# A change to a kernel

A Trainium2 kernel in Tile for eight cores. Each change is traced through the code before it is run; then its result is given, and at the end why.

## The inputs

From the reference program:

~~~python
kernel_name = 'mk_cond_resid_d4_seqx_r4_8c1319'
~~~

The reference program's inputs, by name, type and shape, before any split over the cores:

~~~text
x: bfloat16 [4, 512, 512]
fside_BxSx1_0: bfloat16 [4, 512, 1]
cond_2048: bfloat16 [4, 512]
L1_cond_W_emb: bfloat16 [512, 1024]
L1_cond_b_emb: bfloat16 [1024]
L1_cond_g_norm: bfloat16 [512]
L1_cond_W_qkv: bfloat16 [512, 1536]
L1_cond_g_q: bfloat16 [32]
L1_cond_g_k: bfloat16 [32]
L1_cond_W_out: bfloat16 [512, 512]
L2_cond_W_ih: bfloat16 [512, 1536]
L2_cond_W_hh: bfloat16 [512, 1536]
L2_cond_b_ih: bfloat16 [1536]
L2_cond_b_hh: bfloat16 [1536]
L3_cond_ada_w: bfloat16 [512, 3072]
L3_cond_ada_b: bfloat16 [3072]
L3_cond_qkv_w: bfloat16 [512, 6144]
L3_cond_qkv_b: bfloat16 [6144]
L3_cond_out_w: bfloat16 [2048, 512]
L3_cond_out_b: bfloat16 [512]
L3_cond_ffn_w1: bfloat16 [512, 2048]
L3_cond_ffn_b1: bfloat16 [2048]
L3_cond_ffn_w2: bfloat16 [2048, 512]
L3_cond_ffn_b2: bfloat16 [512]
~~~

## The kernel

This version passes the check below. Parts that the changes do not touch are left out, as marked.

~~~python
import numpy as np
import ml_dtypes
import concourse.bass as bass
import concourse.tile as tile
from concourse import mybir
from concourse.replica_groups import get_hbm_peer
from concourse.libnrt import PhysicalAddress, logical_to_physical_core_id
from concourse.kernels.custom_comms.operand import DstId, remote_transfer, get_peer_info
BF = mybir.dt.bfloat16
F32 = mybir.dt.float32
I32 = mybir.dt.int32
ALU = mybir.AluOpType
ACTF = mybir.ActivationFunctionType
AX = mybir.AxisListType
ds = bass.ds
KTOP = 5120
NIT = 7
GTOL = 2.0 ** -5
def input_shard_spec():
    b = ("core_a", "core_b")
    return {
        "x": (b, None, None),
        "fside_BxSx1_0": (b, None, None),
        "cond_2048": (b, None),
    }
def kernel(tc, ins, outs):
    nc = tc.nc
    out = outs[0]
    I = ins
    G = [list(range(8))]
    V, S, P, T, SP = nc.vector, nc.scalar, nc.gpsimd, nc.tensor, nc.sync
    mm = T.matmul
    pid = nc.partition_id()
    half = pid % 2
    with tc.sbuf_pool(name="sb", bufs=1) as sb, tc.psum_pool(name="psp", bufs=8) as psp, \
# ... lines 36 to 38 left out
        def st(shape, dt, name):
            return sb.tile(shape, dt, name=name)
        def ste(shape, dt, name):
            return ep.tile(shape, dt, name=name)
        def ps(dt=F32, n=512):
            return psp.tile([128, n], dt, name="ps", tag="ps")
        carr = [st([128, 4], BF, f"carr{k}") for k in range(NIT)]
        xnO = st([128, 2, 4, 128], BF, "xnO")
        yrc = st([128, 1024], BF, "yrc")
        oR = st([128, 2, 256], BF, "oR")
        with tc.collective(replica_groups=G, shared_outs=[c[:] for c in carr] + [xnO[:], yrc[:], oR[:]],
                           sems=NIT + 4) as cc:
            def pair(sem, src, dst):
                for arm in tc.SwitchCoreId([mybir.EngineType.Pool], n=128):
                    hp = get_hbm_peer(arm.pa)
                    cc.remote_dma_fused([remote_transfer(
                        dst_ids=[DstId(rid=hp.peer_routing_id, pnc=hp.peer_pid)], dma_engine_mask=hp.peer_dma_mask,
                        remote_sem=sem.sem, src=src, dst=dst)])
                cc.wait_inc(sem, 16, acquire=[dst])
            eps = st([128, 1], F32, "eps")
# ... lines 59 to 62 left out
            S.activation(out=dumm[:, 0:1], in_=eps[:], func=ACTF.Exp)
            xt = ste([128, 4, 512], BF, "xt")
            vecA = ste([8, 128], BF, "vecA")
            vecB = ste([128, 128], BF, "vecB")
            own0, oth0 = half * 256, 256 - half * 256
            fs = I["fside_BxSx1_0"]
            SP.dma_start(out=xt[:, 0, :], in_=I["x"][0, ds(own0, 128), :])
            S.dma_start(out=vecA[0:2, :], in_=fs[0, ds(own0, 256), 0].rearrange("(a p) -> a p", p=128))
            SP.dma_start(out=xt[:, 1, :], in_=I["x"][0, ds(own0 + 128, 128), :])
            S.dma_start(out=vecA[2:4, :], in_=fs[0, ds(oth0, 256), 0].rearrange("(a p) -> a p", p=128))
            S.dma_start(out=vecA[4:8, :], in_=I["cond_2048"][0, :].rearrange("(a p) -> a p", p=128))
            for j in range(2):
                SP.dma_start(out=xt[:, 2 + j, :], in_=I["x"][0, ds(oth0 + j * 128, 128), :])
            identd = nc.inline_tensor(np.eye(128, dtype=np.float32), name="identf")
            identf = st([128, 128], F32, "identfs")
            S.dma_start(out=identf[:], in_=identd[:, :])
            condb = ste([128, 512], BF, "condb")
            SP.dma_start(out=condb[:], in_=I["cond_2048"][0:1, :].to_broadcast([128, 512]))
            probj = nc.inline_tensor(np.concatenate([
                2.0 ** (-3 - 0.5 * np.arange(2, 33)),
                2.0 ** (-3 + 0.25) * np.append(2.0 ** (-0.5 * np.arange(2, 32)) - 2.0 ** (-0.5 * np.arange(3, 33)), 2.0 ** -16.0),
                np.arange(1, 64)]).astype(np.float32)[None], name="probj")
            pcst = ste([128, 125], F32, "pcst")
            SP.dma_start(out=pcst[:], in_=probj[:, :].to_broadcast([128, 125]))
            V.memset(vecB[:], 0.0)
            R = {"fs0": 0, "fs1": 2, "cond": 4}
            row = [0]
            def vrow(key, ap, n):
                SP.dma_start(out=vecB[row[0]:row[0] + n, :], in_=ap)
                R[key] = row[0] + 8
                row[0] += n
            def ldw(name, ap, kk, n, eng=SP, alloc=None):
                t = (alloc or ste)([128, kk, n], BF, name)
                eng.dma_start(out=t[:], in_=ap.rearrange("(k p) n -> p k n", p=128))
                return t
            ident = st([128, 128], BF, "ident")
            V.tensor_copy(out=ident[:], in_=identf[:])
            w_emb = ldw("w_emb", I["L1_cond_W_emb"], 4, 1024)
            w_qkv1 = ste([128, 4, 3, 256], BF, "w_qkv1")
            for i in range(3):
                SP.dma_start(out=w_qkv1[:, :, i, :],
                             in_=I["L1_cond_W_qkv"][:, ds(i * 512 + half * 256, 256)].rearrange("(k p) n -> p k n", p=128))
            for key, nm, n in (("b_emb", "L1_cond_b_emb", 8), ("g_norm", "L1_cond_g_norm", 4)):
                vrow(key, I[nm][:].rearrange("(a p) -> a p", p=128), n)
            for key, nm in (("g_q", "L1_cond_g_q"), ("g_k", "L1_cond_g_k")):
                for r in range(4):
                    SP.dma_start(out=vecB[row[0]:row[0] + 1, r * 32:(r + 1) * 32], in_=I[nm][:].unsqueeze(0))
                R[key] = row[0] + 8
                row[0] += 1
            for key, nm, n in (("b_ih", "L2_cond_b_ih", 12), ("b_hh", "L2_cond_b_hh", 12),
                               ("ada_b", "L3_cond_ada_b", 24), ("out_b", "L3_cond_out_b", 4),
                               ("ffn_b1", "L3_cond_ffn_b1", 16), ("ffn_b2", "L3_cond_ffn_b2", 4)):
                vrow(key, I[nm][:].rearrange("(a p) -> a p", p=128), n)
            for key, off in (("bq", 0), ("bk", 2048), ("bv", 4096)):
                vrow(key, I["L3_cond_qkv_b"][ds(off + half * 1024, 1024)].rearrange("(a p) -> a p", p=128), 8)
            assert row[0] <= 128
            hf = st([128, 1], F32, "hf")
            hfr = nc.inline_tensor(np.array([[0.0], [1.0]], np.float32), name="hfr")
            SP.dma_start(out=hf[:], in_=hfr[ds(half, 1), :].to_broadcast([128, 1]))
            w_out1 = ste([128, 4, 512], BF, "w_out1")
            for i, o in ((0, own0), (1, oth0)):
                SP.dma_start(out=w_out1[:, i * 2:i * 2 + 2, :],
                             in_=I["L1_cond_W_out"][ds(o, 256), :].rearrange("(k p) n -> p k n", p=128))
            w_ih = ldw("w_ih", I["L2_cond_W_ih"], 4, 1536, SP, st)
            w_hh = ldw("w_hh", I["L2_cond_W_hh"], 4, 1536, SP, st)
            ada_w = ldw("ada_w", I["L3_cond_ada_w"], 4, 3072, SP)
            onesf = st([128, 128], F32, "onesf")
            V.memset(onesf[:], 1.0)
            nhalfm = ste([128, 128], F32, "nhalfm")
            V.memset(nhalfm[:], -0.5)
            onesb = st([128, 128], BF, "onesb")
            V.memset(onesb[:], 1.0)
            onesn = st([128, 1], BF, "onesn")
            V.memset(onesn[:], 1.0 / 512)
            expo = st([128, 2], F32, "expo")
            V.memset(expo[:, 0:1], 0.637)
            V.memset(expo[:, 1:2], -0.5)
            def warm(n):
                p = ps()
                for _ in range(n):
                    tc.keep_in_program_order(mm(p[:, :], lhsT=onesb[:], rhs=w_qkv1[:, 0, 0:2, :], start=True, stop=True))
            vc = st([128, 136], F32, "vc")
            pv = ps(BF, 1024)
            T.transpose(pv[:, 0:8], vecA[:], ident[0:8, 0:8])
            V.tensor_copy(out=vc[:, 0:8], in_=pv[:, 0:8])
            def col(key, i=0, n=1):
                return vc[:, R[key] + i:R[key] + i + n]
            condT = st([128, 4], BF, "condT")
            V.tensor_copy(out=condT[:], in_=col("cond", 0, 4))
            rmax = ste([128, 4], F32, "rmax")
            e = ste([128, 4, 512], F32, "e")
# ... lines 154 to 157 left out
            for j in range(4):
                V.tensor_reduce(out=rmax[:, j:j + 1], in_=xt[:, j, :], axis=AX.X, op=ALU.max, negate=True)
                S.activation(out=e[:, j, :], in_=xt[:, j, :], func=ACTF.Exp, bias=rmax[:, j:j + 1], scale=1.0,
                             accum_out=rsum[:, j:j + 1])
            V.tensor_reduce(out=bnd[:, 1:2], in_=condb[:], axis=AX.X, op=ALU.max, apply_absolute_value=True)
            samp = ste([128, 4, 8], F32, "samp")
            for j in range(4):
                V.reciprocal(out=f[:, j:j + 1], in_=rsum[:, j:j + 1])
                V.scalar_tensor_tensor(out=f[:, j:j + 1], in0=f[:, j:j + 1],
                                       scalar=float(np.float32(1.0) / np.sqrt(np.float32(512))),
                                       in1=col("fs0", j), op0=ALU.mult, op1=ALU.mult)
                V.scalar_tensor_tensor(out=v[:, j, :], in0=e[:, j, :], scalar=f[:, j:j + 1], in1=condb[:],
                                       op0=ALU.mult, op1=ALU.mult)
# ... lines 171 to 181 left out
            for j in range(4):
                off = (half * 256 + j * 128) if j < 2 else (256 - half * 256 + (j - 2) * 128)
                P.affine_select(out=v[:, j, ds(off, 128)], in_=v[:, j, ds(off, 128)], pattern=[[-1, 128]],
                                compare_op=ALU.not_equal, fill=-3.0e38, base=0, channel_multiplier=1)
            gem = ste([128, 64, 32], BF, "gem")
            cq = ste([128, 64], BF, "cq")
            V.tensor_tensor(out=gem[:, 0:31, :], in0=samp[:].rearrange("p a b -> p (a b)").unsqueeze(1).to_broadcast([128, 31, 32]),
                            in1=probs[:, 0:31].unsqueeze(2).to_broadcast([128, 31, 32]), op=ALU.is_ge)
            with nc.allow_low_precision("small integer counts are exact in bf16"):
                V.tensor_reduce(out=cq[:, 0:31], in_=gem[:, 0:31, :], axis=AX.X, op=ALU.add)
# ... lines 192 to 200 left out
            ND = 960
            HALFA = (2048 - ND) * 64.0
            def count(t, nm):
                cD = ste([128, 1], F32, "cD" + nm)
                sA = ste([128, 1], F32, "sA" + nm)
                V.tensor_scalar(out=junk[:, 0:ND], in0=vf[:, 0:ND], scalar1=t, scalar2=0.0, op0=ALU.is_ge,
                                op1=ALU.add, accum_out=cD[:])
                S.activation(out=junk2[:, ND:2048], in_=vf[:, ND:2048], func=ACTF.Sign, bias=t, scale=-1.0, accum_out=sA[:])
                p = ps()
                mm(p[:, 0:1], lhsT=onesf[:], rhs=cD[:], start=True, stop=False)
                mm(p[:, 0:1], lhsT=nhalfm[:], rhs=sA[:], start=False, stop=True)
                return p[:, 0:1]
# ... lines 213 to 221 left out
            MG = 1.006
# ... lines 223 to 243 left out
            V.scalar_tensor_tensor(out=wv[:, 0:1792], in0=vf[:, 0:1792], scalar=hi[:], in1=vf[:, 0:1792],
                                   op0=ALU.is_lt, op1=ALU.mult)
            def matvec(w, kk, nchunk, rhs, name):
                p = ps()
                for m in range(nchunk):
                    for k in range(kk):
                        mm(p[:, m:m + 1], lhsT=w(k, m), rhs=rhs[:, k:k + 1], start=(k == 0), stop=(k == kk - 1))
                return p
# ... lines 252 to 262 left out
            DR = 3
# ... lines 264 to 322 left out
            def st_a(j):
                V.scalar_tensor_tensor(out=x0[:, j, :], in0=v[:, j, :], scalar=thr[:], in1=xt[:, j, :], op0=ALU.is_ge,
                                       op1=ALU.add)
                S.activation(out=junk[:, j * 512:(j + 1) * 512], in_=x0[:, j, :], func=ACTF.Square,
                             accum_out=ssq[:, j:j + 1])
                S.activation(out=rst[:, j:j + 1], in_=ssq[:, j:j + 1], func=ACTF.Sqrt, bias=eps[:], scale=1.0 / 512)
            def st_b(j):
# ... lines 330 to 332 left out
                for c in (2, 3, 0, 1):
                    T.transpose(p2[c // 2][:, c * 128:(c + 1) * 128], xn[:, j, c * 128:(c + 1) * 128], ident[:])
                for c in (2, 3, 0, 1):
                    p = p2[c // 2]
                    if c < 2 and j != 0:
                        V.tensor_scalar(out=xnT[:, j, c, :], in0=p[:, c * 128:(c + 1) * 128], scalar1=A1[:, c:c + 1],
                                        scalar2=ss1[:, 4 + c:5 + c], op0=ALU.mult, op1=ALU.add)
                    else:
                        S.activation(out=xnT[:, j, c, :], in_=p[:, c * 128:(c + 1) * 128], func=ACTF.Identity,
                                     scale=A1[:, c:c + 1], bias=ss1[:, 4 + c:5 + c])
            def st_c(j):
                sq = ep.tile([128, 512], BF, name="sq", bufs=2)
# ... lines 345 to 351 left out
                n_ = ep.tile([128, 16], F32, name="nrm", bufs=2)
                V.tensor_reduce(out=n_[:], in_=sq[:].rearrange("p (h d) -> p h d", d=32), axis=AX.X, op=ALU.add)
                S.activation(out=n_[:], in_=n_[:], func=ACTF.Sqrt, bias=eps[:], scale=1.0 / 32)
                if j == 2:
                    V.tensor_copy(out=Va[:, j, :, 0:32], in_=p[:, 0:256].rearrange("p (h d) -> p h d", d=32))
                else:
                    S.activation(out=Va[:, j, :, 0:32], in_=p[:, 0:256].rearrange("p (h d) -> p h d", d=32), func=ACTF.Copy)
                if j == 1:
                    S.activation(out=dumm[:, 0:1], in_=n_[:, 0:1], func=ACTF.Exp, scale=0.0)
                pkq[j], nrm[j] = pqk, n_
            def st_d(j):
                n_ = nrm.pop(j)
                p = pkq.pop(j)
                ri = ep.tile([128, 16], F32, name="nri", bufs=2)
                V.reciprocal(out=ri[:], in_=n_[:])
                kk = ep.tile([128, 256], BF, name="kk", bufs=2)
                V.tensor_tensor(out=kk[:].rearrange("p (h d) -> p h d", d=32), in0=p[:, 256:512].rearrange("p (h d) -> p h d", d=32),
                                in1=ri[:, 8:16].unsqueeze(2).to_broadcast([128, 8, 32]), op=ALU.mult)
                V.tensor_tensor(out=kq[j % 2][:].rearrange("p c (r x) -> p c r x", x=160)[:, :, :, 0:32],
                                in0=p[:, 0:256].rearrange("p (c r d) -> p c r d", c=2, d=32),
                                in1=ri[:, 0:8].rearrange("p (c r) -> p c r", c=2).unsqueeze(3).to_broadcast([128, 2, 4, 32]),
                                op=ALU.mult)
                nrm[j] = kk
            def st_e(j):
                kk = nrm.pop(j)
                p = ps(BF, 1024)
                for c in range(2):
                    T.transpose(p[:, c * 128:(c + 1) * 128], kk[:, c * 128:(c + 1) * 128], ident[:])
                S.activation(out=kT[:, :, j * 128:(j + 1) * 128], in_=p[:, 0:256].rearrange("p (c t) -> p c t", c=2),
                             func=ACTF.Copy, scale=col("g_k"))
                p = ps(BF, 1024)
                for c in range(2):
                    for r in range(4):
                        i = c * 4 + r
                        T.transpose(p[:, i * 128:(i + 1) * 128], kq[j % 2][:, c, r * 128:(r + 1) * 128], ident[:])
                V.tensor_scalar(out=qT[:, :, :, j * 128:(j + 1) * 128].rearrange("p r c t -> p c r t"),
                                in0=p[:].rearrange("p (c r t) -> p c r t", c=2, r=4), scalar1=gq[:], scalar2=None, op0=ALU.mult)
            for f_, j in ((st_a, 0), (st_a, 1), (st_b, 0), (st_a, 2), (st_a, 3), (st_b, 1), (st_c, 0), (st_b, 2), (st_d, 0), (st_c, 1),
                          (st_b, 3), (st_e, 0), (st_d, 1), (st_c, 2), (st_e, 1), (st_d, 2), (st_c, 3), (st_e, 2), (st_d, 3),
                          (st_e, 3)):
                f_((j + 2) % 4)
            for j in range(2):
                P.tensor_scalar(out=mk[:, j, :], in0=v[:, j, :], scalar1=thr[:], scalar2=None, op0=ALU.is_ge)
            o1 = ste([128, 2, 512], BF, "o1")
            oT = ste([128, 4, 256], BF, "oT")
            rec = st([128, 2, 16], F32, "rec")
            idL = ste([128, 128], BF, "idL")
            idH = ste([128, 128], BF, "idH")
            P.tensor_scalar(out=idH[:], in0=identf[:], scalar1=hf[:], scalar2=None, op0=ALU.mult)
            P.tensor_tensor(out=idL[:], in0=identf[:], in1=idH[:], op=ALU.subtract)
            def l1_s(u, j2):
                qs, h = 256 - (u // 8) * 256, u % 8
                c = h // 4
                if u not in pts:
                    pts[u] = ep.tile([128, 4, 256], BF, name="pt1", bufs=6)
                p = ps()
                for jj in range(2):
                    j = j2 * 2 + jj
                    mm(p[:, jj * 256:(jj + 1) * 256], lhsT=kT[:, c, j * 128:(j + 1) * 128],
                       rhs=qT[:, h % 4, c, qs:qs + 256], start=True, stop=True)
                S.activation(out=pts[u][:, j2 * 2:j2 * 2 + 2, :].rearrange("p a b -> p (a b)"), in_=p[:], func=ACTF.Exp)
            def l1_o(u, pt, p):
                for qb in range(2):
                    for j in range(4):
                        o = (qb * 4 + u % 4) * 33
                        mm(p[:, o:o + 33], lhsT=pt[:, j, qb * 128:(qb + 1) * 128], rhs=Va[:, j, u % 8, :],
                           start=(j == 0), stop=(j == 3))
            def l1_n(c, p):
                for qb in range(2):
                    pov = p[:, qb * 132:(qb + 1) * 132].rearrange("p (h d) -> p h d", d=33)
                    V.reciprocal(out=rec[:, qb, c * 4:c * 4 + 4], in_=pov[:, :, 32])
                    V.tensor_tensor(out=o1[:, qb, c * 128:(c + 1) * 128].rearrange("p (h d) -> p h d", d=32),
                                    in0=pov[:, :, 0:32],
                                    in1=rec[:, qb, c * 4:c * 4 + 4].unsqueeze(2).to_broadcast([128, 4, 32]), op=ALU.mult)
            def l1_t(c):
                p = ps(BF, 1024)
                for qb in range(2):
                    T.transpose(p[:, qb * 128:(qb + 1) * 128], o1[:, qb, c * 128:(c + 1) * 128], ident[:])
                V.tensor_copy(out=oT[:, c, :], in_=p[:, 0:256])
                if c == 1:
                    pair(cc.sems[NIT + 3], oT[:, 0:2, :], oR[:])
            pa_ = ps()
            ada = st([128, 24], F32, "ada")
            def ada_part(m0, m1):
                for m in range(m0, m1):
                    for k in range(4):
                        mm(pa_[:, m:m + 1], lhsT=ada_w[:, k, m * 128:(m + 1) * 128], rhs=condT[:, k:k + 1], start=(k == 0),
                           stop=(k == 3))
            pts = {}
            for u in range(4):
                l1_s(u, 1)
            l1_s(0, 0)
            po = None
            for u in range(16):
                if u < 15:
                    if u >= 3:
                        l1_s(u + 1, 1)
                    l1_s(u + 1, 0)
                if u % 4 == 0:
                    po = ps()
                if u % 4 == 2 and u > 4:
                    l1_t(u // 4 - 1)
                l1_o(u, pts[u], po)
                if 3 <= u < 11:
                    ada_part((u - 3) * 3, (u - 2) * 3)
                if u % 4 == 3:
                    l1_n(u // 4, po)
            V.tensor_tensor(out=ada[:], in0=pa_[:, 0:24], in1=col("ada_b", 0, 24), op=ALU.add)
            sc1p = st([128, 4], F32, "sc1p")
            V.tensor_scalar(out=sc1p[:], in0=ada[:, 4:8], scalar1=1.0, scalar2=None, op0=ALU.add)
            sc2p = st([128, 4], F32, "sc2p")
            V.tensor_scalar(out=sc2p[:], in0=ada[:, 16:20], scalar1=1.0, scalar2=None, op0=ALU.add)
            sh1, g1, sh2, g2 = ada[:, 0:4], ada[:, 8:12], ada[:, 12:16], ada[:, 20:24]
            S.activation(out=dumm[:, 1:2], in_=pts[15][:, 3, 0:1], func=ACTF.Sigmoid)
            x1T = st([128, 4, 256], F32, "x1T")
            x1b = st([128, 4, 256], BF, "x1b")
            pw = [ps() for _ in range(4)]
            def wo(kk, src, c, last=False):
                for m in range(4):
                    mm(pw[m][:, 0:256], lhsT=w_out1[:, kk, m * 128:(m + 1) * 128], rhs=src[:, c, :], start=(kk == 2), stop=last)
            wo(2, oR, 0)
            for m in range(4):
                for qb in range(2):
                    for src in (xt, mk):
                        mm(pw[m][:, qb * 128:(qb + 1) * 128], lhsT=src[:, qb, m * 128:(m + 1) * 128], rhs=ident[:],
                           start=False, stop=False)
            wo(3, oR, 1)
            for m in range(4):
                mm(pw[m][:, 0:256], lhsT=(idH if m < 2 else idL)[:], rhs=oR[:, m % 2, :], start=False, stop=False)
            wo(0, oT, 2)
            for m in (0, 2):
                mm(pw[m][:, 0:256], lhsT=(idL if m < 2 else idH)[:], rhs=oT[:, 2, :], start=False, stop=False)
            l1_t(3)
            for m in (1, 3):
                mm(pw[m][:, 0:256], lhsT=(idL if m < 2 else idH)[:], rhs=oT[:, 3, :], start=False, stop=False)
            wo(1, oT, 3, True)
            for m in range(4):
                S.activation(out=x1b[:, m, :], in_=pw[m][:, 0:256], func=ACTF.Copy)
                V.tensor_copy(out=x1T[:, m, :], in_=pw[m][:, 0:256])
            gib = st([128, 12], F32, "gib")
            V.tensor_tensor(out=gib[:, 0:8], in0=col("b_ih", 0, 8), in1=col("b_hh", 0, 8), op=ALU.add)
            V.tensor_copy(out=gib[:, 8:12], in_=col("b_ih", 8, 4))
            h0m = st([128, 4], F32, "h0m")
            V.tensor_scalar(out=h0m[:], in0=col("cond", 0, 4), scalar1=hf[:], scalar2=-1.0,
                            op0=ALU.mult, op1=ALU.mult)
            V.tensor_tensor(out=h0m[:], in0=h0m[:], in1=col("cond", 0, 4), op=ALU.add)
            gi = st([128, 2, 12, 128], BF, "gi")
            def gates_in(s):
                for i, m in enumerate((0, 1, 2, 3, 8, 9, 10, 11, 4, 5, 6, 7)):
                    p = ps()
                    for k in range(4):
                        mm(p[:, 0:128], lhsT=w_ih[:, k, m * 128:(m + 1) * 128], rhs=x1b[:, k, s * 128:(s + 1) * 128],
                           start=(k == 0), stop=(k == 3))
                    if i % 2:
                        V.tensor_scalar(out=gi[:, s, m, :], in0=p[:, 0:128], scalar1=gib[:, m:m + 1], scalar2=None, op0=ALU.add)
                    else:
                        S.activation(out=gi[:, s, m, :], in_=p[:, 0:128], func=ACTF.Identity, bias=gib[:, m:m + 1], scale=1.0)
            epool.__exit__(None, None, None)
            bpool_cm = tc.sbuf_pool(name="lateb", bufs=1, reuse_waits="tile")
            lb = bpool_cm.__enter__()
            lpool_cm = tc.sbuf_pool(name="late", bufs=1, reuse_waits="tile")
            lp = lpool_cm.__enter__()
            def stl(shape, dt, name):
                return lp.tile(shape, dt, name=name)
            def stb(shape, dt, name):
                return lb.tile(shape, dt, name=name)
            w_qkv3 = stl([128, 4, 3, 1024], BF, "w_qkv3")
            for i in range(3):
                SP.dma_start(out=w_qkv3[:, :, i, :],
                             in_=I["L3_cond_qkv_w"][:, ds(i * 2048 + half * 1024, 1024)].rearrange("(k p) n -> p k n", p=128))
            w_out3 = stl([128, 8, 512], BF, "w_out3")
            w1 = stb([128, 4, 2048], BF, "w1")
            w2 = stb([128, 16, 512], BF, "w2")
            def part(dst, src, k0, k1):
                tc.keep_in_program_order(S.dma_start(
                    out=dst[:, k0:k1, :], in_=src[k0 * 128:k1 * 128, :].rearrange("(k p) n -> p k n", p=128)))
            late = [(w2, I["L3_cond_ffn_w2"], 0, 8), (w2, I["L3_cond_ffn_w2"], 8, 16), (w_out3, I["L3_cond_out_w"][ds(half * 1024, 1024), :], 0, 8),
                    (w1, I["L3_cond_ffn_w1"], 0, 2), (w1, I["L3_cond_ffn_w1"], 2, 4)]
            Hs = [[st([128, 4, 129], BF, f"H{s}{q}") for q in range(2)] for s in range(2)]
            zs = [st([128, 4, 129], BF, f"z{s}") for s in range(2)]
            bs = [st([128, 4, 129], BF, f"b{s}") for s in range(2)]
            for s in range(2):
                P.memset(zs[s][:, :, 0:1], 0.0)
            pg = ps()
            gb = st([128, 8], BF, "gb")
            V.tensor_copy(out=gb[:, 0:4], in_=g2)
            V.tensor_copy(out=gb[:, 4:8], in_=g1)
            pg1 = ps()
            for c in range(8):
                mm((pg, pg1)[c // 4][:, (c % 4) * 128:(c % 4 + 1) * 128], lhsT=gb[:, c:c + 1].to_broadcast([128, 128]), rhs=ident[:],
                   start=True, stop=True)
            g2r = stl([128, 512], BF, "g2r")
            g1r = stl([128, 512], BF, "g1r")
            kp = tc.keep_in_program_order
            for it in range(NIT):
                cur, nxt = it % 2, 1 - it % 2
                HAn, HBn = Hs[0][nxt], Hs[1][nxt]
                for s in range(2):
                    Hc, Hn = Hs[s][cur], Hs[s][nxt]
                    r_ = wk.tile([128, 4, 128], BF, name="r_")
                    t1 = wk.tile([128, 4, 128], BF, name="t1")
                    zm = wk.tile([128, 4, 128], BF, name="zm")
                    n_ = wk.tile([128, 4, 128], BF, name="n_")
                    if it == 0:
                        gates_in(s)
                        srcr, srcz = gi[:, s, 0:4, :], gi[:, s, 4:8, :]
                    else:
                        pr, pm, pn, pz = ps(), ps(), ps(), ps()
                        for (p, g, cs) in ((pr, 0, range(4)), (pm, 8, (2, 3)), (pn, 8, (0, 1)), (pz, 4, range(4))):
                            if g != 8:
                                mm(p[:], lhsT=ident[:], rhs=gi[:, s, g:g + 4, :].rearrange("p a b -> p (a b)"), start=True, stop=False)
                            for c in cs:
                                for k in range(4):
                                    mm(p[:, c * 128:(c + 1) * 128], lhsT=w_hh[:, k, (g + c) * 128:(g + c + 1) * 128],
                                       rhs=Hc[:, k, 0:128], start=(g == 8 and k == 0), stop=(k == 3 and (g == 8 or c == 3)))
                        srcr, srcz = (q[:].rearrange("p (a b) -> p a b", a=4) for q in (pr, pz))
                    fl = "p a b -> p (a b)"
                    kp(S.activation(out=r_[:], in_=srcr, func=ACTF.Sigmoid))
                    if it == 0:
                        for c in range(4):
                            kp(V.tensor_scalar(out=t1[:, c, :], in0=r_[:, c, :], scalar1=col("b_hh", 8 + c), scalar2=None,
                                               op0=ALU.mult))
                    else:
                        hn = wk.tile([128, 2, 128], BF, name="hn")
                        for c in range(2):
                            kp(V.scalar_tensor_tensor(out=t1[:, c, :], in0=pn[:, c * 128:(c + 1) * 128],
                                                      scalar=col("b_hh", 8 + c), in1=r_[:, c, :], op0=ALU.add, op1=ALU.mult))
                        for c in range(2, 4):
                            kp(S.activation(out=hn[:, c - 2, :], in_=pm[:, c * 128:(c + 1) * 128], func=ACTF.Identity,
                                            bias=col("b_hh", 8 + c), scale=1.0))
                        kp(V.tensor_tensor(out=t1[:, 2:4, :], in0=hn[:], in1=r_[:, 2:4, :], op=ALU.mult))
                    kp(V.tensor_tensor(out=t1[:], in0=t1[:], in1=gi[:, s, 8:12, :], op=ALU.add))
# ... lines 584 to 587 left out
                    if s == 1:
                        kp(V.tensor_copy(out=bs[s][:, :, 0], in_=HAn[:, :, 128]))
                    elif it == 0:
                        kp(V.tensor_copy(out=bs[s][:, :, 0], in_=h0m[:]))
                    else:
                        kp(V.scalar_tensor_tensor(out=bs[s][:, :, 0], in0=carr[it - 1][:], scalar=hf[:], in1=h0m[:],
                                                  op0=ALU.mult, op1=ALU.add))
                    kp(V.tensor_tensor_scan(out=Hn[:].rearrange(fl), data0=zs[s][:].rearrange(fl), data1=bs[s][:].rearrange(fl),
                                            initial=0.0, op0=ALU.mult, op1=ALU.add))
                if it < NIT - 1:
                    cout = wk.tile([128, 4], BF, name="cout")
                    kp(V.tensor_copy(out=cout[:], in_=HBn[:, :, 128]))
                    pair(cc.sems[it], cout[:], carr[it][:])
                if 1 <= it <= 5:
                    part(*late[it - 1])
                if it == 0:
                    kp(S.activation(out=g2r[:], in_=pg[:], func=ACTF.Copy))
                    kp(S.activation(out=g1r[:], in_=pg1[:], func=ACTF.Copy))
            fin = NIT % 2
            x2T = st([128, 4, 256], F32, "x2T")
            x2b = stl([128, 4, 256], BF, "x2b")
            def ln_blocks(xf, xb, scp, sh, dst, sqx, n, pin, pre=None, wm=None, wr=None):
                kq = kp if pin else (lambda i: i)
                km = kp if wm else (lambda i: i)
                def hold(i):
                    if wm and wm[i]:
                        p = ps()
                        for _ in range(wm[i]):
                            kp(mm(p[:], lhsT=onesb[:], rhs=wr, start=True, stop=True))
                hold(0)
                stat, m2, rn, t = [], [], [], []
                for s in range(n):
                    sq_ = lb.tile([128, 4, 128], BF, name="lnq", bufs=2)
                    kq(S.activation(out=sq_[:], in_=sqx(s), func=ACTF.Square))
                    p = ps()
                    for i, src in ((0, xb(s)), (1, sq_[:])):
                        for k in range(4):
                            km(mm(p[:, i:i + 1], lhsT=src[:, k, :], rhs=onesn[:, 0:1], start=(k == 0), stop=(k == 3)))
                    stat.append(p)
                    hold(1 + s)
                for s in range(n):
# ... lines 629 to 631 left out
                    m2.append(lb.tile([128, 4], F32, name="lnm", bufs=2))
# ... lines 633 to 638 left out
                    rn.append(lb.tile([128, 1], F32, name="lnr", bufs=2))
                    kp(P.tensor_tensor(out=rn[s][:], in0=m_[:, 2:3], in1=expo[:, 1:2], op=ALU.pow))
                    pb = ps()
                    km(mm(pb[:, 0:128], lhsT=m_[:, 0:1].to_broadcast([128, 128]), rhs=identf[:], start=True, stop=True))
                    hold(3 + s)
                    t.append(lb.tile([128, 4, 128], F32, name="lnt", bufs=2))
                    kq(V.tensor_tensor(out=t[s][:], in0=xf(s), in1=pb[:, 0:128].unsqueeze(1).to_broadcast([128, 4, 128]),
                                       op=ALU.subtract))
                for s in range(n):
                    pr_ = ps()
                    km(mm(pr_[:, 0:128], lhsT=rn[s][:, 0:1].to_broadcast([128, 128]), rhs=identf[:], start=True, stop=True))
                    hold(5 + s)
                    t2 = lb.tile([128, 4, 128], BF, name="lnt2", bufs=2)
                    kq(V.tensor_tensor(out=t2[:], in0=t[s][:], in1=pr_[:, 0:128].unsqueeze(1).to_broadcast([128, 4, 128]),
                                       op=ALU.mult))
                    d = dst(s)
                    for c in range(4):
                        if c % 2 == 0:
                            kq(V.tensor_scalar(out=d[:, c, :], in0=t2[:, c, :], scalar1=scp[:, c:c + 1], scalar2=sh[:, c:c + 1],
                                               op0=ALU.mult, op1=ALU.add))
                        else:
                            kq(S.activation(out=d[:, c, :], in_=t2[:, c, :], func=ACTF.Identity, scale=scp[:, c:c + 1],
                                            bias=sh[:, c:c + 1]))
            def blk(x):
                return lambda s: x[:, :, s * 128:(s + 1) * 128]
            xnS = stl([128, 2, 4, 128], BF, "xnS")
            def one(x, s):
                return lambda _: x[:, :, s * 128:(s + 1) * 128]
            for s in range(2):
                tk = slice(s * 128, (s + 1) * 128)
                V.tensor_tensor(out=x2b[:, :, tk], in0=x1T[:, :, tk], in1=Hs[s][fin][:, :, 1:129], op=ALU.add)
                ln_blocks(one(x2T, s), one(x2b, s), sc1p[:], sh1, lambda _: xnS[:, s, :, :], one(x2b, s), 1, False,
                          lambda _: kp(P.tensor_tensor(out=x2T[:, :, tk], in0=x1T[:, :, tk], in1=Hs[s][fin][:, :, 1:129],
                                                       op=ALU.add)),
                          (4, 2, 0, 3, 0, 4, 0) if s == 0 else (0, 2, 0, 2, 0, 0, 0), Hs[0][fin][:, :, 1:129])
            pair(cc.sems[NIT], xnS[:], xnO[:])
            for h in range(8):
# ... lines 676 to 682 left out
            def l3_v(o, s):
                src = (xnS, xnO)[o]
                for n in range(2):
                    p = ps()
                    for k in range(4):
                        mm(p[:], lhsT=src[:, s, k, :], rhs=w_qkv3[:, k, 2, n * 512:(n + 1) * 512], start=(k == 0), stop=(k == 3))
                    dst = v3[:, o * 2 + s, n * 4:(n + 1) * 4, 0:128]
                    if n:
                        S.activation(out=dst, in_=p[:].rearrange("p (h d) -> p h d", d=128), func=ACTF.Copy)
                    else:
                        V.tensor_copy(out=dst, in_=p[:].rearrange("p (h d) -> p h d", d=128))
# ... lines 694 to 722 left out
            def conv(s):
                df = lp.tile([128, 4, 129], BF, name="df", bufs=1)
                tc.keep_in_program_order(V.tensor_tensor(out=df[:], in0=Hs[s][0][:], in1=Hs[s][1][:], op=ALU.subtract))
                tc.keep_in_program_order(V.tensor_reduce(out=dmax[:, s:s + 1], in_=df[:].rearrange("p a b -> p (a b)"), axis=AX.X,
                                                         op=ALU.max, apply_absolute_value=True))
            def att_s(h):
                pt = lp.tile([128, 4, 512], BF, name="pt3", bufs=2)
                for j in range(4):
                    p = ps()
                    mm(p[:], lhsT=k3[:, h, j * 128:(j + 1) * 128], rhs=q3[:, h, :], start=True, stop=True)
                    S.activation(out=pt[:, j, :], in_=p[:], func=ACTF.Exp, scale=float(128 ** -0.5))
                return pt
            def att_o(h, pt):
                on = lp.tile([128, 4, 128], BF, name="on", bufs=2)
# ... lines 737 to 749 left out
            def att_t(h, on):
                p = ps(BF, 1024)
                for qb in range(4):
                    T.transpose(p[:, qb * 128:(qb + 1) * 128], on[:, qb, :], ident[:])
                V.tensor_copy(out=o3[:, h, :], in_=p[:, 0:512])
# ... lines 755 to 817 left out
        gat = lc.tile([128, 4, 8, 258], BF, name="gat")
        xn2 = lc.tile([128, 2, 4, 128], BF, name="xn2")
        hT = lc.tile([128, 16, 256], BF, name="hT")
        fo = lc.tile([128, 4, 258], BF, name="fo")
        V.tensor_copy(out=fo[:, :, 256:258], in_=good[:, 5:6].unsqueeze(2).to_broadcast([128, 4, 2]))
        bg = st([128, 4], BF, "bg")
        V.tensor_tensor(out=bg[:], in0=g2, in1=col("ffn_b2", 0, 4), op=ALU.mult)
# ... lines 825 to 870 left out
        def slow_path():
            fl = "p a b -> p (a b)"
            def colsum(src, n):
                p = ps()
                mm(p[:, 0:n], lhsT=onesf[:], rhs=src, start=True, stop=True)
                return p
            def colmax(src, tile_):
                p = ps()
                T.transpose(p[0:1, 0:128], src, identf[:])
                m = tile_([1, 1], F32, "cmx")
                V.tensor_reduce(out=m[:], in_=p[0:1, 0:128], axis=AX.X, op=ALU.max)
                p2 = ps()
                mm(p2[:, 0:1], lhsT=onesf[0:1, :], rhs=m[:], start=True, stop=True)
                return p2
            def softmax_pt(sp, q, scale, tag):
                mx = q.tile([128, 2], F32, name="mx" + tag, tag="mx", bufs=2)
                V.tensor_reduce(out=mx[:, 0:1], in_=sp, axis=AX.X, op=ALU.max)
                V.tensor_scalar(out=mx[:, 0:1], in0=mx[:, 0:1], scalar1=-scale, scalar2=None, op0=ALU.mult)
                pe = q.tile([128, 512], BF, name="pe" + tag, tag="pe", bufs=2)
# ... lines 890 to 894 left out
                pt = q.tile([128, 4, 128], BF, name="ptt" + tag, tag="ptt", bufs=2)
                V.tensor_copy(out=pt[:].rearrange(fl), in_=p[:, 0:512])
                return pt, mx[:, 1:2]
            with tc.sbuf_pool(name="s0", bufs=1) as q0:
                x0 = q0.tile([128, 4, 512], F32, name="sx0")
                X = q0.tile([128, 4, 512], F32, name="sX")
                with tc.sbuf_pool(name="s1", bufs=1) as q:
                    n_ = [0]
                    def t_(shape, dt, name):
                        n_[0] += 1
                        return q.tile(shape, dt, name=f"{name}{n_[0]}")
# ... lines 906 to 996 left out
                with tc.sbuf_pool(name="s2", bufs=1) as q:
                    wq = q.tile([128, 4, 1536], BF, name="swq")
                    SP.dma_start(out=wq[:], in_=I["L1_cond_W_qkv"].rearrange("(k p) n -> p k n", p=128))
                    wo = q.tile([128, 4, 512], BF, name="swo")
                    SP.dma_start(out=wo[:], in_=I["L1_cond_W_out"].rearrange("(k p) n -> p k n", p=128))
                    xT = q.tile([128, 4, 512], BF, name="sxT")
                    kT = q.tile([128, 4, 512], BF, name="skT")
                    qT = q.tile([128, 4, 512], BF, name="sqT")
                    Vs = q.tile([128, 4, 512], BF, name="sV")
                    o1 = q.tile([128, 4, 512], BF, name="so1")
                    for j in range(4):
                        xn = q.tile([128, 512], BF, name="sxn", bufs=2)
                        r_ = q.tile([128, 18], F32, name="sr", bufs=2)
# ... lines 1010 to 1018 left out
                        for i, dst in ((0, qT), (1, kT), (2, Vs)):
# ... lines 1020 to 1026 left out
                            sq = q.tile([128, 512], BF, name="ssq", bufs=2)
# ... lines 1028 to 1066 left out
                with tc.sbuf_pool(name="s3", bufs=1) as q:
                    xb = q.tile([128, 4, 512], BF, name="sxb")
                    V.tensor_copy(out=xb[:], in_=X[:])
                    g_ = q.tile([128, 12, 512], BF, name="sgi")
# ... lines 1071 to 1075 left out
                    Hall = q.tile([128, 4, 512], BF, name="sH")
                    hf_ = q.tile([128, 4], F32, name="shf")
                    hb_ = q.tile([128, 4], BF, name="shb")
                    V.tensor_copy(out=hf_[:], in_=col("cond", 0, 4))
                    V.tensor_copy(out=hb_[:], in_=col("cond", 0, 4))
                    a_ = q.tile([128, 12], F32, name="sa")
                    gt_ = q.tile([128, 12], F32, name="sgt")
# ... lines 1083 to 1101 left out
                with tc.sbuf_pool(name="s4", bufs=1) as q:
                    xn3 = q.tile([128, 4, 4, 128], BF, name="sxn3")
                    for b in range(4):
                        xb = q.tile([128, 4, 128], BF, name="sxb3", bufs=2)
# ... lines 1106 to 1108 left out
                    xo = q.tile([128, 2, 4, 128], BF, name="sxo")
                    V.tensor_copy(out=xo[:], in_=xn3[:, ds(half * 2, 2), :, :])
                    V.tensor_copy(out=x2T[:], in_=X[:, :, ds(half * 256, 256)])
                    ya = q.tile([128, 4, 256], F32, name="sya")
                    for h in range(16):
                        wh = q.tile([128, 4, 3, 128], BF, name="swh", bufs=2)
                        bh = q.tile([128, 3], BF, name="sbh", bufs=2)
# ... lines 1116 to 1119 left out
                        woh = q.tile([128, 512], BF, name="swoh", bufs=2)
                        SP.dma_start(out=woh[:], in_=I["L3_cond_out_w"][h * 128:(h + 1) * 128, :])
                        bf_ = q.tile([128, 3], F32, name="sbf", bufs=2)
                        V.tensor_copy(out=bf_[:], in_=bh[:])
                        kh = q.tile([128, 512], BF, name="skh", bufs=2)
                        qh = q.tile([128, 256], BF, name="sqh", bufs=2)
                        vh = q.tile([128, 4, 128], BF, name="svh", bufs=2)
# ... lines 1127 to 1138 left out
                        oh = q.tile([128, 256], BF, name="soh", bufs=2)
                        for qb in range(2):
# ... lines 1141 to 1146 left out
                            on = q.tile([128, 128], BF, name="son", bufs=2)
# ... lines 1148 to 1171 left out
~~~

## The check

Each version is built for the chip and then run in the instruction-level simulator with its race detector on. The run must end, and the outputs must be finite and agree with the reference within bounds. A version can fail by a data race, a semaphore race, a deadlock, NaN or inf, wrong values, a read of memory that it has not written, or a refusal by the build. The simulator fills memory that was never written with NaN and refuses most reads of bytes that still belong to an earlier tile. Tile gives a tile its slot at its first write; tiles of one tag take their slots in the order in which the code first writes them, while other ready work may be reordered; a deadlock over slots is found when the kernel is built. The race detector takes semaphore waits and drains, with what follows from them, as order. Queue order serves between TensorE's matmuls and transposes, except in the row-tile case below; on another engine it does not order a compute instruction's write after an earlier compute instruction's read, whatever the distance. It also counts as data races, when nothing orders them, two engines on one PSUM bank and 32-partition quadrant, reads included; two matmuls from different row tiles of one tiling mode into one bank and quadrant; and two Pool instructions in which different Q7 cores both read or both write the same 16 partitions, the cores being counted from each operand's start partition. A wait on an engine's compute instruction covers its earlier compute instructions. Most reads of SBUF or PSUM bytes last written under another tensor's name are refused, padding included.

## Change 1, to the kernel above

~~~diff
--- before.py
+++ after.py
@@ -125,7 +125,7 @@
                              in_=I["L1_cond_W_out"][ds(o, 256), :].rearrange("(k p) n -> p k n", p=128))
             w_ih = ldw("w_ih", I["L2_cond_W_ih"], 4, 1536, SP, st)
             w_hh = ldw("w_hh", I["L2_cond_W_hh"], 4, 1536, SP, st)
-            ada_w = ldw("ada_w", I["L3_cond_ada_w"], 4, 3072, SP)
+            ada_w = ldw("ada_w", I["L3_cond_ada_w"], 4, 3072, SP, st)
             onesf = st([128, 128], F32, "onesf")
             V.memset(onesf[:], 1.0)
             nhalfm = ste([128, 128], F32, "nhalfm")
@@ -430,18 +430,24 @@
                 V.tensor_copy(out=oT[:, c, :], in_=p[:, 0:256])
                 if c == 1:
                     pair(cc.sems[NIT + 3], oT[:, 0:2, :], oR[:])
-            pa_ = ps()
-            ada = st([128, 24], F32, "ada")
-            def ada_part(m0, m1):
-                for m in range(m0, m1):
-                    for k in range(4):
-                        mm(pa_[:, m:m + 1], lhsT=ada_w[:, k, m * 128:(m + 1) * 128], rhs=condT[:, k:k + 1], start=(k == 0),
-                           stop=(k == 3))
             pts = {}
             for u in range(4):
                 l1_s(u, 1)
             l1_s(0, 0)
             po = None
+            x1T = st([128, 4, 256], F32, "x1T")
+            x1b = st([128, 4, 256], BF, "x1b")
+            pw = []
+            def pwv(m):
+                return pw[m // 2][:, (m % 2) * 256:(m % 2 + 1) * 256]
+            def wo(kk, src, c, last=False):
+                for m in range(4):
+                    mm(pwv(m), lhsT=w_out1[:, kk, m * 128:(m + 1) * 128], rhs=src[:, c, :], start=(kk == 2 and m % 2 == 0), stop=last)
+            def resid(m):
+                for qb in range(2):
+                    for src in (xt, mk):
+                        mm(pwv(m)[:, qb * 128:(qb + 1) * 128], lhsT=src[:, qb, m * 128:(m + 1) * 128], rhs=ident[:],
+                           start=False, stop=False)
             for u in range(16):
                 if u < 15:
                     if u >= 3:
@@ -452,46 +458,34 @@
                 if u % 4 == 2 and u > 4:
                     l1_t(u // 4 - 1)
                 l1_o(u, pts[u], po)
-                if 3 <= u < 11:
-                    ada_part((u - 3) * 3, (u - 2) * 3)
+                if u == 12:
+                    pw.extend((ps(), ps()))
+                    wo(2, oR, 0)
+                if u == 13:
+                    for m in range(4):
+                        resid(m)
+                if u == 14:
+                    wo(3, oR, 1)
+                    for m in range(4):
+                        mm(pwv(m), lhsT=(idH if m < 2 else idL)[:], rhs=oR[:, m % 2, :], start=False, stop=False)
                 if u % 4 == 3:
                     l1_n(u // 4, po)
-            V.tensor_tensor(out=ada[:], in0=pa_[:, 0:24], in1=col("ada_b", 0, 24), op=ALU.add)
-            sc1p = st([128, 4], F32, "sc1p")
-            V.tensor_scalar(out=sc1p[:], in0=ada[:, 4:8], scalar1=1.0, scalar2=None, op0=ALU.add)
-            sc2p = st([128, 4], F32, "sc2p")
-            V.tensor_scalar(out=sc2p[:], in0=ada[:, 16:20], scalar1=1.0, scalar2=None, op0=ALU.add)
-            sh1, g1, sh2, g2 = ada[:, 0:4], ada[:, 8:12], ada[:, 12:16], ada[:, 20:24]
             S.activation(out=dumm[:, 1:2], in_=pts[15][:, 3, 0:1], func=ACTF.Sigmoid)
-            x1T = st([128, 4, 256], F32, "x1T")
-            x1b = st([128, 4, 256], BF, "x1b")
-            pw = [ps() for _ in range(4)]
-            def wo(kk, src, c, last=False):
-                for m in range(4):
-                    mm(pw[m][:, 0:256], lhsT=w_out1[:, kk, m * 128:(m + 1) * 128], rhs=src[:, c, :], start=(kk == 2), stop=last)
-            wo(2, oR, 0)
-            for m in range(4):
-                for qb in range(2):
-                    for src in (xt, mk):
-                        mm(pw[m][:, qb * 128:(qb + 1) * 128], lhsT=src[:, qb, m * 128:(m + 1) * 128], rhs=ident[:],
-                           start=False, stop=False)
-            wo(3, oR, 1)
-            for m in range(4):
-                mm(pw[m][:, 0:256], lhsT=(idH if m < 2 else idL)[:], rhs=oR[:, m % 2, :], start=False, stop=False)
             wo(0, oT, 2)
             for m in (0, 2):
-                mm(pw[m][:, 0:256], lhsT=(idL if m < 2 else idH)[:], rhs=oT[:, 2, :], start=False, stop=False)
+                mm(pwv(m), lhsT=(idL if m < 2 else idH)[:], rhs=oT[:, 2, :], start=False, stop=False)
             l1_t(3)
             for m in (1, 3):
-                mm(pw[m][:, 0:256], lhsT=(idL if m < 2 else idH)[:], rhs=oT[:, 3, :], start=False, stop=False)
+                mm(pwv(m), lhsT=(idL if m < 2 else idH)[:], rhs=oT[:, 3, :], start=False, stop=False)
             wo(1, oT, 3, True)
             for m in range(4):
-                S.activation(out=x1b[:, m, :], in_=pw[m][:, 0:256], func=ACTF.Copy)
-                V.tensor_copy(out=x1T[:, m, :], in_=pw[m][:, 0:256])
+                S.activation(out=x1b[:, m, :], in_=pwv(m), func=ACTF.Copy)
+                V.tensor_copy(out=x1T[:, m, :], in_=pwv(m))
             gib = st([128, 12], F32, "gib")
             V.tensor_tensor(out=gib[:, 0:8], in0=col("b_ih", 0, 8), in1=col("b_hh", 0, 8), op=ALU.add)
             V.tensor_copy(out=gib[:, 8:12], in_=col("b_ih", 8, 4))
             h0m = st([128, 4], F32, "h0m")
+            ada = st([128, 24], F32, "ada")
             V.tensor_scalar(out=h0m[:], in0=col("cond", 0, 4), scalar1=hf[:], scalar2=-1.0,
                             op0=ALU.mult, op1=ALU.mult)
             V.tensor_tensor(out=h0m[:], in0=h0m[:], in1=col("cond", 0, 4), op=ALU.add)
@@ -532,14 +526,6 @@
             bs = [st([128, 4, 129], BF, f"b{s}") for s in range(2)]
             for s in range(2):
                 P.memset(zs[s][:, :, 0:1], 0.0)
-            pg = ps()
-            gb = st([128, 8], BF, "gb")
-            V.tensor_copy(out=gb[:, 0:4], in_=g2)
-            V.tensor_copy(out=gb[:, 4:8], in_=g1)
-            pg1 = ps()
-            for c in range(8):
-                mm((pg, pg1)[c // 4][:, (c % 4) * 128:(c % 4 + 1) * 128], lhsT=gb[:, c:c + 1].to_broadcast([128, 128]), rhs=ident[:],
-                   start=True, stop=True)
             g2r = stl([128, 512], BF, "g2r")
             g1r = stl([128, 512], BF, "g1r")
             kp = tc.keep_in_program_order
@@ -601,6 +587,22 @@
                 if 1 <= it <= 5:
                     part(*late[it - 1])
                 if it == 0:
+                    pa_ = matvec(lambda k, m: ada_w[:, k, m * 128:(m + 1) * 128], 4, 24, condT, "ada")
+                    V.tensor_tensor(out=ada[:], in0=pa_[:, 0:24], in1=col("ada_b", 0, 24), op=ALU.add)
+                    sc1p = st([128, 4], F32, "sc1p")
+                    V.tensor_scalar(out=sc1p[:], in0=ada[:, 4:8], scalar1=1.0, scalar2=None, op0=ALU.add)
+                    sc2p = st([128, 4], F32, "sc2p")
+                    V.tensor_scalar(out=sc2p[:], in0=ada[:, 16:20], scalar1=1.0, scalar2=None, op0=ALU.add)
+                    sh1, g1, sh2, g2 = ada[:, 0:4], ada[:, 8:12], ada[:, 12:16], ada[:, 20:24]
+                    pg = ps()
+                    gb = st([128, 8], BF, "gb")
+                    V.tensor_copy(out=gb[:, 0:4], in_=g2)
+                    V.tensor_copy(out=gb[:, 4:8], in_=g1)
+                    pg1 = ps()
+                    for c in range(8):
+                        mm((pg, pg1)[c // 4][:, (c % 4) * 128:(c % 4 + 1) * 128], lhsT=gb[:, c:c + 1].to_broadcast([128, 128]), rhs=ident[:],
+                           start=True, stop=True)
+                if it == 1:
                     kp(S.activation(out=g2r[:], in_=pg[:], func=ACTF.Copy))
                     kp(S.activation(out=g1r[:], in_=pg1[:], func=ACTF.Copy))
             fin = NIT % 2
~~~

### Trace

1. Hunks in order.
 - `ada_w`: [128, 4, 3072] BF, 24576 bytes per partition, allocator `ste` (pool `ep`) becomes `st` (pool `sb`).
 - Attention prologue: `pa_` and `ada_part` go. `x1T`, `x1b`, `pw` and `wo` move up. `pwv(m)` puts two 256-column groups in one bank, and `start` holds only for `kk == 2 and m % 2 == 0`.
 - Attention loop: at u = 12, 13, 14 the output projection of `oR` and the residuals are issued. The ada vector work and the later block go, and evacuation reads `pwv(m)`.
 - `ada` is declared near `h0m`.
 - `pg`, `pg1`, `gb` leave the place before the recurrence.
 - Recurrence: it == 0 gains the ada matvec, `sc1p`, `sc2p`, the four slices, `gb` and the `pg`/`pg1` matmuls. The `g2r`/`g1r` copies move to it == 1.

2. Do two groups in one bank lose a partial sum? `wo(2, oR, 0)` runs m = 0 with start, m = 1 without, m = 2 with start, m = 3 without. The 256 fp32 columns of m = 0 fill bytes 0..1023 and m = 1 fills 1024..2047. The start of m = 0 clears the bits of the whole bank, so m = 1 finds clear bits and overwrites. This is the first idiom in the Trainium skill's PSUM page: `first_mm` on the first matmul only, disjoint columns. Later writes all have start=False and add. For m = 1 the terms are wo(2), resid, wo(3), idH, wo(0), idL on oT 3, wo(1): the same list as before. The values hold, provided m = 0 is issued before m = 1; the two need the same operands and TensorE keeps issue order for PSUM writes.

3. Are the operands ready at u = 12? `l1_t(1)` runs at u = 10 (`u % 4 == 2 and u > 4`) and sends `oT[:, 0:2, :]` through `pair(cc.sems[NIT + 3], ...)`, whose `wait_inc(sem, 16, acquire=[dst])` precedes any read of `oR` in program text. A core's send depends on its own attention up to u = 7 and not on `pw`, so two peers cannot wait on each other here. `mk`, `idH`, `idL` are written by Pool before the loop, and `xt` much earlier. `oT` columns 2 and 3 are still read only after `l1_t(2)` (u = 14) and `l1_t(3)`.

4. PSUM slots in the attention, tag `ps`, eight. At u = 12: one `po`, two of `pw`, then score tiles one at a time that `S.activation` frees; `l1_t(3)` takes one more. Formerly `pw` took four and `pa_` one. Five or fewer are held for long, so no cycle forms.

5. Evacuation: `S.activation(... in_=pwv(m))` and `V.tensor_copy(... in_=pwv(m))` read the same bank. ScalarE and VectorE reading one bank and quadrant collide, but both accesses are to one tile. Tile's tracker serializes a same-bank pair of two engines within a tensor, and m = 0 against m = 1 now falls under that too.

6. Recurrence at it = 0: `matvec` allocates one bank, 24 columns, `condT` from `sb`, `start=(k == 0)` per column; a finished column keeps its data when bits are cleared. `ada_w` would be read after `epool.__exit__`, which is why it moved to `st`. `sh1`, `g1`, `sh2`, `g2`, `sc1p`, `sc2p` have their printed readers in the `ln_blocks` calls and at `bg`, all later. No name is read before its binding in the printed lines.

7. Slots across it = 0 and 1: `pg` and `pg1` hold two until the end of it = 1. Each s then needs `pr, pm, pn, pz`. With six left, s = 0 takes four, s = 1 takes two and waits for the banks of s = 0, whose readers are `kp` instructions ahead of the `g2r` copies. `gb` depends only on `pa_`. No cycle.

8. Does the longer life of `ada_w` fit? Previously its 24576 bytes lay in `ep` and were freed before `lateb` and `late` opened. Now they stay beside both. The full total is not printed, but a floor can be formed from printed shapes, bytes per partition.
 `sb` without `ada_w`: xnO 2048, yrc 2048, oR 1024, identf and ident 768, w_out1 4096, w_ih and w_hh 24576, onesf and onesb 768, vc 544, x1T and x1b 6144, gi 6144, Hs 4128, zs and bs 4128, x2T 4096. Sum 60512.
 `lateb`: w1 and w2 32768, lnq 2 × 1024, lnt 2 × 2048, lnt2 2 × 1024. Sum 40960.
 `late`: w_qkv3 24576, w_out3 8192, g2r and g1r 2048, x2b 2048, xnS 2048, df 1032, pt3 2 × 4096, on 2 × 1024. Sum 50184.

9. The attention tensors are declared on unseen lines, but their uses fix minimum sizes. `k3[:, h, j*128...]` for 8 heads and 512 keys is 8192. `q3[:, h, :]` feeding a 512-column `p[:]` is 8192. `o3[:, h, :]` receives 512 columns, 8192. `v3` is 4 × 8 × at least 128, 8192. Sum 32768, alive with `w_qkv3` and `w_out3` whichever open pool holds them.

10. `wk` is used in the recurrence: r_, t1, zm, n_ of 1024 each and hn 512, at least 4608 for a single buffer. Floor before the change: 60512 + 40960 + 50184 + 32768 + 4608 = 189032. With `ada_w` in `sb`: 213608.

11. The Trainium skill's SBUF page gives 224 KiB less 16 KiB of descriptor scratch, about 208 KiB. The old floor leaves 23960 bytes; the new one is 616 over. Left out of the floor are, among others, `carr`, `eps`, `hf`, `gib`, `h0m`, `rec`, `ada`, paddings, any second `wk` buffer (about 4608) and tiles on unseen lines, all of which only add. `epool` shrinking by 24576 gives no relief, since it is closed when `late` is open. The margin depends on pools reserving all their tiles together, as one slot per bufs=1 tag implies.

12. Weighing: shared banks, slot order, `oR` and the moved ada work close on quoted lines. The persistent 24 KiB does not close, and allocation at build precedes any run. The forecast is that the build will refuse the kernel for lack of SBUF space; the remaining doubt is in the unseen pool lines.

Verdict before the run: the build refuses it (chance of passing: 30 in 100).

### Result

The version was refused by the build.

~~~text
ValueError: Not enough space for pool "late" with 87.09375 kb per partition, max_allocated=0 in MemoryType.SB. There was 69.90625 kb per partition left
Pool allocated at kernel.py:563
~~~

## Trying a fix

Steps 8 to 11 found it: `ada_w` in `sb` holds 24 KiB beside `late`, which asks for 87.09375 kb where 69.90625 are left, 17.1875 short. Its life ends at `it == 0`, so it can share the equal slot of `w_qkv3`, loaded afterwards.

~~~diff
--- before.py
+++ after.py
@@ -126,5 +126,4 @@
             w_ih = ldw("w_ih", I["L2_cond_W_ih"], 4, 1536, SP, st)
             w_hh = ldw("w_hh", I["L2_cond_W_hh"], 4, 1536, SP, st)
-            ada_w = ldw("ada_w", I["L3_cond_ada_w"], 4, 3072, SP, st)
             onesf = st([128, 128], F32, "onesf")
             V.memset(onesf[:], 1.0)
@@ -510,8 +509,7 @@
             def stb(shape, dt, name):
                 return lb.tile(shape, dt, name=name)
-            w_qkv3 = stl([128, 4, 3, 1024], BF, "w_qkv3")
-            for i in range(3):
-                SP.dma_start(out=w_qkv3[:, :, i, :],
-                             in_=I["L3_cond_qkv_w"][:, ds(i * 2048 + half * 1024, 1024)].rearrange("(k p) n -> p k n", p=128))
+            def stbig(shape, dt, name):
+                return lp.tile(shape, dt, name=name, tag="wbig")
+            ada_w = ldw("ada_w", I["L3_cond_ada_w"], 4, 3072, SP, stbig)
             w_out3 = stl([128, 8, 512], BF, "w_out3")
             w1 = stb([128, 4, 2048], BF, "w1")
@@ -589,4 +587,8 @@
                 if it == 0:
                     pa_ = matvec(lambda k, m: ada_w[:, k, m * 128:(m + 1) * 128], 4, 24, condT, "ada")
+                    w_qkv3 = stbig([128, 4, 3, 1024], BF, "w_qkv3")
+                    for i in range(3):
+                        SP.dma_start(out=w_qkv3[:, :, i, :],
+                                     in_=I["L3_cond_qkv_w"][:, ds(i * 2048 + half * 1024, 1024)].rearrange("(k p) n -> p k n", p=128))
                     V.tensor_tensor(out=ada[:], in0=pa_[:, 0:24], in1=col("ada_b", 0, 24), op=ALU.add)
                     sc1p = st([128, 4], F32, "sc1p")
~~~

Both tiles take 24576 bytes, so `late` stays at 87.09375 kb while `sb` gives 24 back: 93.90625 are left, 6.8125 spare. `w_qkv3` is written after the matvec's last read in program text, so the shared slot forms no cycle, and all its bytes are rewritten. The remaining risks are a left-out early use of either weight, and a fault in the shared `pw` banks that the refusal hid. Both seem small. Chance of passing: 83 in 100.

The patched version stopped with an error in the simulator.

~~~text
concourse.bass_interp.WorkerFailure: Worker process crashed during simulation: 1 (exit code 1), 2 (exit code 1), 7 (exit code 1), 8 (exit code 1)
Worker 1 raised RuntimeError: I-1138: start=False matmul into ps_1044 outside an open accumulation group in that PSUM bank (none started, already stopped, or the data belongs to another group): missing start=True?
(The other workers' errors are in this exception's `raised`, and on stderr.)
~~~

### A second try, on top of the first

The space fault is gone and one that it hid now shows. Worker 1 met a `start=False` matmul into `ps_1044` with no open group of its own in the bank. Only the shared `pw` banks lack a start and stop of their own per column group. `wo(2, oR, 0)` opens columns 0 to 255 for even `m`, and odd `m` enters columns 256 to 511 with `start=False`. `wo(1, oT, 3, True)` stops even `m` first, after which odd `m` still adds with `start=False`. The message does not say which of the two it met, so the patch changes both: one start over all 512 columns and one stop at the bank's last matmul, as `pr` has. The `oR` identity term uses one `lhsT` per bank and can open it.

~~~diff
--- before.py
+++ after.py
@@ -442,5 +442,5 @@
             def wo(kk, src, c, last=False):
                 for m in range(4):
-                    mm(pwv(m), lhsT=w_out1[:, kk, m * 128:(m + 1) * 128], rhs=src[:, c, :], start=(kk == 2 and m % 2 == 0), stop=last)
+                    mm(pwv(m), lhsT=w_out1[:, kk, m * 128:(m + 1) * 128], rhs=src[:, c, :], start=False, stop=(last and m % 2 == 1))
             def resid(m):
                 for qb in range(2):
@@ -460,4 +460,6 @@
                 if u == 12:
                     pw.extend((ps(), ps()))
+                    for b in range(2):
+                        mm(pw[b][:], lhsT=(idH, idL)[b][:], rhs=oR[:].rearrange("p a b -> p (a b)"), start=True, stop=False)
                     wo(2, oR, 0)
                 if u == 13:
@@ -466,6 +468,4 @@
                 if u == 14:
                     wo(3, oR, 1)
-                    for m in range(4):
-                        mm(pwv(m), lhsT=(idH if m < 2 else idL)[:], rhs=oR[:, m % 2, :], start=False, stop=False)
                 if u % 4 == 3:
                     l1_n(u // 4, po)
~~~

Each bank is opened over its 512 columns by a matmul whose product the old per-`m` identity matmuls gave, and closed only by odd `m` of `wo(1, oT, 3, True)`. Every matmul between lies in an open group, and the sum has the same terms in another order. The risk is that ready matmuls on disjoint columns leave program order near the stop, or that the simulator hides a later fault. Equal operands make the first unlikely. Chance of passing: 82 in 100.

The patched version passed the check.

The run bears out the shared slot and the single-group banks, not on a chip. It shows that the early even stop offended, not the odd start: `py` too has its only start at `m == 0 and h == 0`, its other `m` enter with `start=False`, and it passes. "Only the shared `pw` banks lack a start and stop of their own per column group" is false: `pr` and `pz` have one start over the bank too. The patch cures both faults for the check. It gives up the early `ada_w` load and makes `w_qkv3` wait for the matvec. Four `pw` banks, each with one group as before the change, would keep the group rule too; that was not run.

## Why change 1 failed

Pools that are open together must fit one partition. The rule comes from the message; the size of `ada_w` comes from the code. Before the change its `ste` allocation and the `ada_part` calls in the attention loop protected it: its last read came before `epool.__exit__(None, None, None)`.

The second fault has another rule, from the simulator's message: in this kernel a `start=False` matmul must find an accumulation group open in its bank, started and not already stopped. Before the change each `pw[m]` had a bank to itself, started by `wo(2, oR, 0)` and stopped by `wo(1, oT, 3, True)`. The rule is stricter than the values require. By the Trainium skill's PSUM page, a write without a start to columns whose bits are clear overwrites, and the stop flag has no observed effect. So the second patch removes no wrong value that the trace or the run shows; it meets the check's group rule. The first patch removes the lack of space.

On a chip. The build refuses this version, so no program exists and nothing reaches a chip.

The trace in hindsight. The forecast was right, and by the real cause. Steps 8 to 11 led to it and their additions recount, but step 8 is false in counting `w_out1`, 4096 bytes, in `sb`: the code allocates it with `ste`, so it is gone when `late` opens. Without it the floors of step 10 are 184936 before the change and 209512 after it. Step 11 is therefore false in "the new one is 616 over" and in the 23960 bytes left before: the new floor is about 3,300 under the limit and the old one leaves about 27,900. The printed shapes alone do not decide the case; the left-out tiles and buffers do, and the message shows the shortage.

Step 2 holds on the values, but it did not ask whether the check accepts a matmul without a start after the other group's stop in the bank. Step 12 is therefore false in counting the shared banks as closed: once the space fault was gone, the simulator stopped on them.

Step 7 is false in "`gb` depends only on `pa_`": `gb` copies slices of `ada`, which also adds `col("ada_b", 0, 24)`. No slot is held by that. Step 6 is also wrong on the printed readers: `g1` and `g2` are first read by the `gb` copies, just after their binding, and `sh2` and `sc2p` have no printed reader. Its conclusion that no name is read before its binding in the printed lines still holds.

Steps 9 and 10 inferred `k3`, `q3`, `o3`, `v3` and `wk` from uses, since their declarations are left out. Step 11 guessed that pools reserve all tiles together; the message, naming one size for `late`, supports it.

The patched version ran the early `oR` work and the ada work at `it == 0` without a deadlock or a race, but with other group flags and another load order than the trace followed.

To carry over. When a change moves a tile's last read past the close of its pool and so puts the tile in a longer-lived pool, count its bytes per partition as still held when each later pool opens. A lower bound summed from printed shapes, and from sizes that the printed uses force, decides only if each tile is counted in the pool that allocates it and the bound passes the limit; here, counted rightly, it does not. When it also packs two accumulations into one PSUM bank, test the start and stop flags against the check's group rule as well as against the values.
